# A change to a kernel

A Trainium2 kernel in Tile for eight cores. Each change is traced through the code before it is run; then its result is given, and at the end why.

## The inputs

From the reference program:

~~~python
kernel_name = 'mk_seq_preln_d1_jaxref_r4_b9e82a'
~~~

The reference program's inputs, by name, type and shape, before any split over the cores:

~~~text
L0_attn_qz: bfloat16 [4, 1024, 256]
L0_attn_ternary_factor_u: bfloat16 [1024, 256]
L0_attn_ternary_factor_v: bfloat16 [1024, 256]
L0_ffn_wq: bfloat16 [256, 256]
L0_ffn_wk: bfloat16 [256, 256]
L0_ffn_wv: bfloat16 [256, 256]
L0_ffn_wo: bfloat16 [256, 256]
L0_ffn_w1: bfloat16 [256, 1024]
L0_ffn_w2: bfloat16 [1024, 256]
L0_ffn_w3: bfloat16 [256, 1024]
L0_ffn_attn_norm_w: bfloat16 [256]
L0_ffn_ff_norm_w: bfloat16 [256]
L0_ffn_moe_norm_w: bfloat16 [256]
L0_ffn_router_w: bfloat16 [256, 8]
L0_ffn_ew1: bfloat16 [8, 256, 256]
L0_ffn_ew2: bfloat16 [8, 256, 256]
L0_ffn_ew3: bfloat16 [8, 256, 256]
~~~

## The kernel

This version passes the check below.

~~~python
import ml_dtypes
import numpy as np
import concourse.bass as bass
from concourse import mybir
from concourse.replica_groups import get_cc_xor_peer_info
BF = mybir.dt.bfloat16
F32 = mybir.dt.float32
ACTF = mybir.ActivationFunctionType
OP = mybir.AluOpType
AX = mybir.AxisListType
EPS = 1e-5
NEG = -30000.0
SAFE = (75.0 / (0.25 * 256.0 * 1.03)) ** 2
def input_shard_spec():
    return {
        "L0_attn_qz": (("core_a", "core_b"), None, None),
        "L0_attn_ternary_factor_u": ("hbm", None),
        "L0_attn_ternary_factor_v": ("hbm", None),
    }
def _tables():
    kc = np.zeros((128, 1024), np.float32)
    qc = np.zeros((2, 128, 512), np.float32)
    for i in range(4):
        kc[32 * i + 16, :] = 1.0
        for j in range(4):
            kc[32 * i + 17 + j, 512 + 128 * j : 512 + 128 * (j + 1)] = 1.0
            qc[0, 32 * i + 17 + j, 128 * j : 128 * (j + 1)] = NEG
    mask = np.where(np.arange(128)[None, :] > np.arange(128)[:, None], NEG, 0.0)
    b16 = ml_dtypes.bfloat16
    return kc, qc.astype(b16), mask.astype(b16)
def kernel(tc, ins, outs):
    nc = tc.nc
    out = outs[0]
    x = ins["L0_attn_qz"]
    kc_np, qc_np, mask_np = _tables()
    kc_d = nc.inline_tensor(kc_np[:, 512:1024].astype(ml_dtypes.bfloat16), name="kconst")
    kb_d = nc.inline_tensor(np.ascontiguousarray(kc_np[:, 0:1]), name="kbias")
    qc_d = nc.inline_tensor(qc_np, name="qconst")
    mk_d = nc.inline_tensor(mask_np, name="cmask")
    bones_np = np.kron(np.eye(4), np.ones((32, 32))).astype(np.float32)
    bo_d = nc.inline_tensor(bones_np, name="blockones")
    id_d = nc.inline_tensor(np.eye(128, dtype=np.float32), name="identf32")
    from contextlib import ExitStack
    with ExitStack() as es:
        sb = es.enter_context(tc.sbuf_pool(name="sb", bufs=1))
        wk = es.enter_context(tc.sbuf_pool(name="wk", bufs=4))
        ps_ctx = tc.psum_pool(name="ps", bufs=1)
        ps = ps_ctx.__enter__()
        def psF():
            return ps.tile([128, 1024], F32, name="F", tag="F", bufs=3)
        def psT():
            return ps.tile([128, 8, 128], BF, name="T", tag="F", bufs=3)
        def psT_f32():
            return ps.tile([128, 512], F32, name="Tf", tag="F", bufs=3)
        def psA():
            return ps.tile([128, 512], F32, name="A", tag="A", bufs=1)
        def psB():
            return ps.tile([128, 512], F32, name="B", tag="B", bufs=1)
        half = nc.sync.partition_id() % 2
        xl = sb.tile([128, 8, 256], BF, name="xl")
        xv = x[0].rearrange("(j two p) d -> two p j d", two=2, p=128)
        uf = sb.tile([128, 4, 256], BF, name="uf")
        vf = sb.tile([128, 4, 256], BF, name="vf")
        halfa = nc.scalar.partition_id() % 2
        nc.sync.dma_start(out=xl[:, 0:4, :], in_=xv[bass.ds(half, 1)].rearrange("o p j d -> (o p) j d"))
        xd = nc.scalar.dma_start(out=xl[:, 4:8, :], in_=xv[bass.ds(1 - halfa, 1)].rearrange("o p j d -> (o p) j d"))
        nc.sync.dma_start(out=uf[:], in_=ins["L0_attn_ternary_factor_u"].rearrange("(m p) d -> p m d", p=128))
        nc.scalar.dma_start(out=vf[:], in_=ins["L0_attn_ternary_factor_v"].rearrange("(m p) d -> p m d", p=128))
        recv = sb.tile([128, 8, 256], BF, name="recv")
        gath = sb.tile([128, 7, 4, 256], BF, name="gath")
        ident = sb.tile([128, 128], BF, name="ident")
        nc.vector.memset(ident[:], 0.0)
        nc.gpsimd.affine_select(out=ident[:], in_=ident[:], pattern=[[-1, 128]], compare_op=OP.not_equal,
                                fill=1.0, base=0, channel_multiplier=1)
        tri = sb.tile([128, 128], BF, name="tri")
        nc.gpsimd.memset(tri[:], 3.0e38)
        nc.gpsimd.affine_select(out=tri[:], in_=tri[:], pattern=[[1, 128]], compare_op=OP.is_ge, fill=0.0,
                                base=0, channel_multiplier=-1)
        wqp = sb.tile([128, 2, 16, 32], BF, name="wqp")
        wkp = sb.tile([128, 2, 16, 32], BF, name="wkp")
        mhalf = sb.tile([128, 4], F32, name="mhalf")
        nc.vector.memset(mhalf[:], -0.5)
        def rsqrt(o, i, scale, n):
            nc.gpsimd.tensor_scalar(o, i, scale, EPS, OP.mult, OP.add)
            nc.gpsimd.tensor_tensor(o, o, mhalf[:, 0:n], OP.pow)
        def ln_stats(src, mv):
            st = wk.tile([128, 6], F32, name="bn")
            nc.vector.bn_stats(out=st[:], in_=src)
            nc.vector.bn_aggr(out=mv, in_=st[:])
        def busy(n, out, lhsT, rhs):
            for _ in range(n):
                nc.tensor.matmul(out, lhsT=lhsT, rhs=rhs, start=True, stop=True)
        fTt = sb.tile([128, 2, 2, 512], BF, name="fTt", tag="r12")
        fT = {"u": fTt[:, 0, :, :], "v": fTt[:, 1, :, :]}
        z = sb.tile([128, 8, 256], BF, name="z", tag="r4")
        mv1 = sb.tile([128, 8, 2], F32, name="mv1")
        rs1 = sb.tile([128, 8], F32, name="rs1")
        nm1 = sb.tile([128, 8], F32, name="nm1")
        zT = sb.tile([128, 2, 1024], BF, name="zT", tag="r5")
        table = sb.tile([128, 1], F32, name="table")
        every = {mybir.EngineType.PE, mybir.EngineType.Activation, mybir.EngineType.DVE, mybir.EngineType.Pool}
        with tc.manual_schedule(engines=every):
            nc.scalar.activation(table[:], mhalf[:, 0:1], ACTF.Sigmoid)
            Fw = psF()
            busy(38, Fw[:, 0:128], ident[:], ident[:])
            for nm, src in (("u", uf), ("v", vf)):
                tp = psT()
                for k in range(2):
                    for m in range(4):
                        nc.tensor.transpose(tp[:, 4 * k + m, :], src[:, m, k * 128 : (k + 1) * 128], ident[:])
                nc.scalar.copy(out=fT[nm], in_=tp[:].rearrange("p (k m) s -> p k (m s)", k=2))
            def stats(ts):
                for i in ts:
                    ln_stats(xl[:, i, :], mv1[:, i, :])
            def norm(hh):
                sl = slice(4 * hh, 4 * hh + 4)
                nc.vector.scalar_tensor_tensor(out=nm1[:, sl], in0=mv1[:, sl, 0], scalar=-1.0, in1=rs1[:, sl],
                                               op0=OP.mult, op1=OP.mult)
                for i in range(4):
                    t = 4 * hh + i
                    if i % 2:
                        nc.scalar.activation(z[:, t, :], xl[:, t, :], ACTF.Identity, bias=nm1[:, t : t + 1],
                                             scale=rs1[:, t : t + 1])
                    else:
                        nc.vector.tensor_scalar(z[:, t, :], xl[:, t, :], mv1[:, t, 0:1], rs1[:, t : t + 1],
                                                OP.subtract, OP.mult)
            def turn(hh):
                tp = psT()
                for i in range(4):
                    t = 4 * hh + i
                    for k in range(2):
                        nc.tensor.transpose(tp[:, 4 * k + i, :], z[:, t, k * 128 : (k + 1) * 128], ident[:])
                o, i_ = zT[:, :, hh * 512 : (hh + 1) * 512], tp[:].rearrange("p (k i) s -> p k (i s)", k=2)
                if hh:
                    nc.vector.tensor_copy(o, i_)
                else:
                    nc.scalar.copy(out=o, in_=i_)
            stats(range(4))
            rsqrt(rs1[:, 0:4], mv1[:, 0:4, 1], 1.0, 4)
            Fw = psF()
            busy(14, Fw[:, 0:128], ident[:], ident[:])
            stats((4, 5))
            norm(0)
            turn(0)
            stats((6, 7))
            rsqrt(rs1[:, 4:8], mv1[:, 4:8, 1], 1.0, 4)
            nc.gpsimd.memset(wqp[:], 0.0)
            nc.gpsimd.memset(wkp[:], 0.0)
            UT = sb.tile([128, 4, 1024], BF, name="UT", tag="r1")
            VT = sb.tile([128, 4, 1024], BF, name="VT", tag="r2")
            def proj_half(n):
                for F, nm in ((psA(), "u"), (psB(), "v")):
                    for k in range(2):
                        nc.tensor.matmul(F[:], lhsT=fT[nm][:, k, 0:128], rhs=zT[:, k, n * 512 : (n + 1) * 512],
                                         start=(k == 0), stop=(k == 1))
                    if nm == "u":
                        nc.vector.tensor_copy(UT[:, 0, n * 512 : (n + 1) * 512], F[:])
                    else:
                        nc.scalar.copy(out=VT[:, 0, n * 512 : (n + 1) * 512], in_=F[:])
            norm(1)
            Fw = psF()
            busy(8, Fw[:, 0:128], ident[:], ident[:])
            proj_half(0)
            turn(1)
            proj_half(1)
        def late(ins_):
            tc.add_manual_dep(ins_.ins, xd.ins.name,
                              mybir.DependencyInfo(mybir.DependencyClass.Sync, mybir.DependencyReason.DATA),
                              reason="weights after the tokens")
        def wload(name, k, n, t=None):
            if t is None:
                t = sb.tile([128, k, n], BF, name="w_" + name)
            late(nc.sync.dma_start(out=t[:, :, :], in_=ins["L0_ffn_" + name].rearrange("(k p) n -> p k n", p=128)))
            return t
        wqk = sb.tile([128, 2, 2, 256], BF, name="wqk", tag="r14")
        wq_r = wload("wq", 2, 256, wqk[:, 0, :, :])
        wk_r = wload("wk", 2, 256, wqk[:, 1, :, :])
        wv = wload("wv", 2, 256)
        rw = wload("router_w", 2, 8)
        kc = sb.tile([128, 512], BF, name="kc")
        late(nc.sync.dma_start(out=kc[:], in_=kc_d[:]))
        kb = sb.tile([128, 1], F32, name="kb")
        late(nc.sync.dma_start(out=kb[:], in_=kb_d[:]))
        qc = sb.tile([128, 512], BF, name="qc")
        late(nc.sync.dma_start(out=qc[:], in_=qc_d[bass.ds(half, 1)].rearrange("o p q -> (o p) q")))
        cmask = sb.tile([128, 128], BF, name="cmask")
        late(nc.sync.dma_start(out=cmask[:], in_=mk_d[:]))
        bones = sb.tile([128, 128], F32, name="bones")
        late(nc.sync.dma_start(out=bones[:], in_=bo_d[:]))
        identf = sb.tile([128, 128], F32, name="identf")
        late(nc.sync.dma_start(out=identf[:], in_=id_d[:]))
        wop = sb.tile([128, 4, 256], BF, name="wop")
        nc.gpsimd.memset(wop[:], 0.0)
        wo_v = ins["L0_ffn_wo"].rearrange("(g i d) n -> i d g n", g=4, i=4)
        for i in range(4):
            late(nc.sync.dma_start(out=wop[32 * i : 32 * i + 16, :, :], in_=wo_v[i]))
        nw = {}
        for nm in ("attn_norm_w", "ff_norm_w", "moe_norm_w"):
            t = sb.tile([128, 256], BF, name=nm)
            late(nc.sync.dma_start(out=t[:], in_=ins["L0_ffn_" + nm][:].partition_broadcast(128)))
            nw[nm] = t
        nc.gpsimd.tensor_copy(wqp[:, :, :, 0:16], wq_r.rearrange("p k (h d) -> p k h d", d=16))
        nc.gpsimd.tensor_copy(wkp[:, :, :, 0:16], wk_r.rearrange("p k (h d) -> p k h d", d=16))
        cnt = [0]
        def evict(o, i):
            cnt[0] += 1
            if cnt[0] % 2:
                nc.vector.tensor_copy(o, i)
            else:
                nc.scalar.copy(out=o, in_=i)
        Ut = sb.tile([128, 4, 8, 128], BF, name="Ut", tag="r3")
        Vt = sb.tile([128, 4, 8, 128], BF, name="Vt", tag="r9")
        def proj(dst, nm, hp, eng):
            F = psF()
            for n in range(2):
                for k in range(2):
                    nc.tensor.matmul(F[:, n * 512 : (n + 1) * 512], lhsT=fT[nm][:, k, hp * 128 : (hp + 1) * 128],
                                     rhs=zT[:, k, n * 512 : (n + 1) * 512], start=(k == 0), stop=(k == 1))
            if eng == "a":
                nc.scalar.copy(out=dst[:, hp, :], in_=F[:])
            else:
                nc.vector.tensor_copy(dst[:, hp, :], F[:])
        def projN(dst, nm, hp):
            F = psF()
            for t in range(8):
                for k in range(2):
                    nc.tensor.matmul(F[:, t * 128 : (t + 1) * 128], lhsT=zT[:, k, t * 128 : (t + 1) * 128],
                                     rhs=fT[nm][:, k, hp * 128 : (hp + 1) * 128], start=(k == 0), stop=(k == 1))
            nc.vector.tensor_copy(dst[:, hp, :, :].rearrange("p t r -> p (t r)"), F[:])
        def natT(dst, src, hp):
            nc.sync.dma_start_transpose(out=dst[:, hp, :, :], in_=src[:, hp, :])
        v1T = sb.tile([128, 4, 1024], BF, name="v1T", tag="r7")
        v2T = sb.tile([128, 4, 1024], BF, name="v2T", tag="r8")
        part1 = sb.tile([128, 1024], F32, name="part1", tag="r6")
        pairs = []
        for hp in range(4):
            for ti, th in enumerate((1, 0) if hp else (0, 1)):
                order = (0, 2, 4, 6) if ti == 0 else (4, 6, 0, 2)
                for pos, st in enumerate(order):
                    pairs.append((hp, th, st, ti, pos))
        live, sgT, acc, quad = {}, {}, {}, {}
        DIRECT = (20, len(pairs) - 1)
        def do_F(p, j):
            hp, th, st, ti, pos = pairs[p]
            F = psF()
            for a in range(2):
                nc.tensor.matmul(F[:, a * 512 : (a + 1) * 512],
                                 lhsT=UT[a * 64 : (a + 1) * 64, hp, (st + j) * 128 : (st + j + 1) * 128],
                                 rhs=VT[a * 64 : (a + 1) * 64, hp, th * 512 : (th + 1) * 512],
                                 start=True, stop=True)
            if j == 0:
                if p % 2 == 0:
                    quad[0] = sb.tile([128, 2, 2, 2, 512], BF, name="sg", tag="e%d" % (p // 2 % 3))
                live[p] = quad[0][:, p % 2]
            sg = live[p]
            nc.scalar.activation(sg[:, j].rearrange("p a t -> p (a t)"), F[:], ACTF.Sigmoid, scale=1.0 / 1024.0)
            if j == 1 and p not in DIRECT:
                t = wk.tile([128, 2, 2, 4, 128], BF, name="sgT", tag="sgT", bufs=5)
                nc.sync.dma_start_transpose(out=t[:].rearrange("p u a c s -> p (u a c) s"),
                                            in_=sg.rearrange("p u a t -> p (u a t)"))
                sgT[p] = lambda a, tt: t[:, :, a, tt, :]
        def do_FT(p, j):
            hp, th, st, ti, pos = pairs[p]
            F = psF()
            for c in range(2):
                tt = 2 * j + c
                for a in range(2):
                    nc.tensor.matmul(F[:, a * 512 + c * 256 : a * 512 + (c + 1) * 256],
                                     lhsT=VT[a * 64 : (a + 1) * 64, hp, (th * 4 + tt) * 128 : (th * 4 + tt + 1) * 128],
                                     rhs=UT[a * 64 : (a + 1) * 64, hp, st * 128 : (st + 2) * 128],
                                     start=True, stop=True)
            if j == 0:
                t = wk.tile([128, 2, 2, 512], BF, name="sgD", tag="sgT", bufs=5)
                sgT[p] = lambda a, tt: t[:, tt // 2, a, (tt % 2) * 256 : (tt % 2) * 256 + 256]
                sgT[p, 0] = t
            nc.scalar.activation(sgT[p, 0][:, j, :, :].rearrange("p a n -> p (a n)"), F[:], ACTF.Sigmoid,
                                 scale=1.0 / 1024.0)
        def do_v2(p):
            hp, th, st, ti, pos = pairs[p]
            if pos == 0:
                acc["v2"] = psA()
            A = acc["v2"]
            for j in range(2):
                for a in range(2):
                    nc.tensor.matmul(A[a * 64 : (a + 1) * 64, :], lhsT=Ut[:, hp, st + j, a * 64 : a * 64 + 64],
                                     rhs=live[p][:, j, a, :], start=(pos == 0 and j == 0), stop=(pos == 3 and j == 1))
            if pos == 3:
                nc.vector.tensor_copy(v2T[:, hp, th * 512 : (th + 1) * 512], A[:])
        def do_v1(p):
            hp, th, st, ti, pos = pairs[p]
            if pos % 2 == 0:
                acc["v1"] = psB()
            B = acc["v1"]
            c = (pos % 2) * 256
            for tt in range(4):
                for a in range(2):
                    nc.tensor.matmul(B[a * 64 : (a + 1) * 64, c : c + 256],
                                     lhsT=Vt[:, hp, th * 4 + tt, a * 64 : a * 64 + 64],
                                     rhs=sgT[p](a, tt), start=(tt == 0), stop=(tt == 3))
            if pos % 2:
                c0 = (st // 4) * 512
                if ti == 0:
                    nc.vector.tensor_copy(part1[:, c0 : c0 + 512], B[:])
                else:
                    nc.vector.tensor_tensor(v1T[:, hp, c0 : c0 + 512], B[:], part1[:, c0 : c0 + 512], OP.add)
        Gs = sb.tile([128, 8, 256], BF, name="Gs", tag="r10")
        xg = sb.tile([128, 8, 256], F32, name="xg", tag="r11")
        xr = xg
        x2 = sb.tile([128, 8, 256], F32, name="x2", tag="r1")
        def do_G(t0):
            G = ps.tile([128, 2, 256], F32, name="G", tag="F", bufs=3)
            for i in range(2):
                n = 0
                for src, fac in ((v1T, uf), (v2T, vf)):
                    for hp in range(4):
                        nc.tensor.matmul(G[:, i, :], lhsT=src[:, hp, (t0 + i) * 128 : (t0 + i + 1) * 128],
                                         rhs=fac[:, hp, :], start=(n == 0), stop=(n == 7))
                        n += 1
            sl = slice(t0, t0 + 2)
            if t0 >= 4:
                nc.scalar.activation(Gs[:, sl, :], G[:], ACTF.Copy, scale=1.0 / 1024.0)
            else:
                nc.vector.scalar_tensor_tensor(out=x2[:, sl, :], in0=G[:], scalar=1.0 / 1024.0, in1=xr[:, sl, :],
                                               op0=OP.mult, op1=OP.add)
        def send(q, dst, src):
            for arm in tc.SwitchCoreId([mybir.EngineType.Pool]):
                pr = get_cc_xor_peer_info(arm.logical, 1, node_id_4=arm.node_id_4)
                cc.remote_dma(dst, src, remote_sem=cc.sems[q], pid=pr.peer_pid, routing_id=pr.peer_routing_id,
                              dma_engine_mask=pr.peer_dma_mask)
        flag = sb.tile([128, 1], mybir.dt.int32, name="flag")
        gsum = sb.tile([128, 4], F32, name="gsum")
        gmx = sb.tile([128, 1], F32, name="gmx")
        def bound(st):
            if st < 2:
                for g in (2 * st, 2 * st + 1):
                    gq = psT_f32()
                    for w, wt in enumerate((wqp, wkp)):
                        for k in range(2):
                            wg = wt[:, k, 4 * g : 4 * g + 4, :].rearrange("p h d -> p (h d)")
                            nc.tensor.matmul(gq[:, w * 128 : (w + 1) * 128], lhsT=wg, rhs=wg, start=(k == 0),
                                             stop=(k == 1))
                    gm = wk.tile([128, 128], F32, name="gm", tag="gm", bufs=2)
                    nc.vector.tensor_tensor(gm[:], gq[:, 0:128], bones[:], OP.mult)
                    nc.vector.tensor_tensor(gm[:], gm[:], gq[:, 128:256], OP.mult)
                    nc.vector.tensor_reduce(gsum[:, g : g + 1], gm[:], AX.X, OP.add)
            elif st == 2:
                gq = psT_f32()
                nc.tensor.matmul(gq[:, 0:4], lhsT=bones[:], rhs=gsum[:], start=True, stop=True)
                nc.vector.tensor_reduce(gmx[:], gq[:, 0:4], AX.X, OP.max)
            else:
                gq = psT_f32()
                nc.tensor.matmul(gq[0:1, 0:128], lhsT=gmx[:], rhs=identf[:], start=True, stop=True)
                nc.vector.tensor_reduce(gmx[0:1, :], gq[0:1, 0:128], AX.X, OP.max)
                nc.vector.tensor_scalar(gmx[0:1, :], gmx[0:1, :], SAFE, None, OP.is_le)
                nc.vector.tensor_scalar(flag[0:1, :], gmx[0:1, :], -1.0, 1.0, OP.mult, OP.add)
        LAG = 4
        NP = len(pairs)
        extra = {}
        for hp in range(1, 4):
            b0 = 8 * (hp - 1)
            extra[b0 + 2] = lambda hp=hp: proj(UT, "u", hp, "v")
            extra[b0 + 3] = lambda hp=hp: proj(VT, "v", hp, "v")
            if hp == 2:
                extra[b0 + 5] = lambda hp=hp: natT(Ut, UT, hp)
            else:
                extra[b0 + 5] = lambda hp=hp: projN(Ut, "u", hp)
            extra[b0 + 6] = lambda hp=hp: natT(Vt, VT, hp)
        for st, p in enumerate((25, 26, 27, 28)):
            extra[p] = lambda st=st: bound(st)
        with tc.manual_schedule(engines={mybir.EngineType.PE, mybir.EngineType.SP}):
            for p in range(NP + LAG):
                if p in DIRECT:
                    do_F(p, 0)
                    do_F(p, 1)
                    do_FT(p, 0)
                    do_FT(p, 1)
                elif p < NP:
                    do_F(p, 0)
                    do_F(p, 1)
                if p == 0:
                    projN(Ut, "u", 0)
                if p == 1:
                    projN(Vt, "v", 0)
                if p in extra:
                    extra[p]()
                if p == NP - 1:
                    warm = sb.tile([128, 1], BF, name="warm")
                    nc.scalar.activation(warm[:], live[p][:, 1, 1, 511:512], ACTF.Exp)
                if 1 <= p <= NP:
                    do_v2(p - 1)
                if p >= LAG:
                    do_v1(p - LAG)
                if p == NP - 3 + LAG:
                    do_G(4)
                if p == NP - 2 + LAG:
                    do_G(6)
        ew = {}
        for n, nm in enumerate(("ew1", "ew3", "ew2")):
            t = sb.tile([128, 8, 2, 256], BF, name=nm, tag="e%d" % n)
            for e4 in range(2):
                nc.sync.dma_start(out=t[:, 4 * e4 : 4 * e4 + 4], in_=ins["L0_ffn_" + nm][4 * e4 : 4 * e4 + 4].rearrange(
                    "e (k p) n -> p e k n", p=128))
            ew[nm] = t
        w1 = wload("w1", 2, 1024)
        w3 = wload("w3", 2, 1024)
        w2 = wload("w2", 8, 256)
        cc = es.enter_context(
            tc.collective(replica_groups=[list(range(8))], shared_outs=[recv[:], gath[:]], sems=5)
        )
        unsafe = nc.values_load(flag[0:1, 0:1], engines=[mybir.EngineType.PE, mybir.EngineType.DVE],
                                min_val=0, max_val=1)
        send(1, recv[:, 0:4, :], Gs[:, 4:8, :])
        cc.wait_inc(cc.sems[1], 16, acquire=[recv[:, 0:4, :]])
        z2 = sb.tile([128, 8, 256], BF, name="z2", tag="r4")
        z2f = sb.tile([128, 4, 256], F32, name="z2f", tag="r6")
        z2l = sb.tile([128, 4, 256], BF, name="z2l", tag="r13")
        mv2 = sb.tile([128, 8, 2], F32, name="mv2")
        rs2 = sb.tile([128, 8], F32, name="rs2")
        nm2 = sb.tile([128, 8], F32, name="nm2")
        xz = sb.tile([128, 4, 256], F32, name="xz", tag="r7")
        def ln2_stats(t0):
            sl = slice(t0, t0 + 2)
            for t in (t0, t0 + 1):
                ln_stats(x2[:, t, :], mv2[:, t, :])
            rsqrt(rs2[:, sl], mv2[:, sl, 1], 1.0, 2)
        def ln2_z(t0, act):
            sl = slice(t0, t0 + 2)
            if act:
                nc.vector.scalar_tensor_tensor(out=nm2[:, sl], in0=mv2[:, sl, 0], scalar=-1.0, in1=rs2[:, sl],
                                               op0=OP.mult, op1=OP.mult)
            for t in (t0, t0 + 1):
                if act:
                    nc.scalar.activation(z2[:, t, :], x2[:, t, :], ACTF.Identity, bias=nm2[:, t : t + 1],
                                         scale=rs2[:, t : t + 1])
                else:
                    nc.vector.tensor_scalar(z2[:, t, :], x2[:, t, :], mv2[:, t, 0:1], rs2[:, t : t + 1],
                                            OP.subtract, OP.mult)
        every = {mybir.EngineType.PE, mybir.EngineType.DVE, mybir.EngineType.Activation, mybir.EngineType.Pool}
        with tc.manual_schedule(engines=every):
            for t0 in (0, 2):
                nc.vector.tensor_tensor(xr[:, t0 : t0 + 2, :], xl[:, t0 : t0 + 2, :], recv[:, t0 : t0 + 2, :], OP.add)
                do_G(t0)
                if not t0:
                    ln2_stats(0)
        ps_ctx.__exit__(None, None, None)
        ps = es.enter_context(tc.psum_pool(name="ps2", bufs=1, reuse_waits="tile"))
        def psS():
            return ps.tile([128, 2, 512], F32, name="S", tag="S", bufs=2)
        hn = [0]
        def tagH():
            hn[0] += 1
            return "H%d" % (hn[0] % 2)
        def psH(tag=None):
            return ps.tile([128, 512], F32, name="H", tag=tag or tagH(), bufs=1)
        def psT(tag=None):
            return ps.tile([128, 8, 128], BF, name="T", tag=tag or tagH(), bufs=1)
        def psA():
            return ps.tile([128, 512], F32, name="A", tag="A", bufs=1)
        def psB():
            return ps.tile([128, 512], F32, name="B", tag="B", bufs=1)
        z2o = sb.tile([128, 2, 512], BF, name="z2o", tag="r5")
        z2s = (z2o[:], recv[:, 4:8, :].rearrange("p j d -> p (j d)").rearrange("p (k s) -> p k s", k=2))
        z2lT = sb.tile([128, 2, 512], BF, name="z2lT", tag="r14")
        KT = sb.tile([128, 4, 1024], BF, name="KT", tag="r2")
        QT = sb.tile([128, 4, 512], BF, name="QT", tag="r12")
        vp = sb.tile([128, 8, 16, 32], BF, name="vp", tag="r9")
        nc.gpsimd.memset(vp[:], 1.0)
        def ln2_T(t0, eng):
            tp = psT()
            for i in range(2):
                for k in range(2):
                    nc.tensor.transpose(tp[:, 2 * k + i, :], z2[:, t0 + i, k * 128 : (k + 1) * 128], ident[:])
            o, i_ = z2o[:, :, t0 * 128 : (t0 + 2) * 128], tp[:, 0:4, :].rearrange("p (k i) s -> p k (i s)", k=2)
            if eng:
                nc.scalar.copy(out=o, in_=i_)
            else:
                nc.vector.tensor_copy(o, i_)
        def ln2_f(t0):
            sl = slice(t0, t0 + 2)
            nc.vector.scalar_tensor_tensor(out=nm2[:, sl], in0=mv2[:, sl, 0], scalar=-1.0, in1=rs2[:, sl],
                                           op0=OP.mult, op1=OP.mult)
            for t in (t0, t0 + 1):
                nc.scalar.activation(z2f[:, t, :], x2[:, t, :], ACTF.Identity, bias=nm2[:, t : t + 1],
                                     scale=rs2[:, t : t + 1])
        def ln2_low(t0):
            for t in (t0, t0 + 1):
                nc.gpsimd.tensor_tensor(z2l[:, t, :], z2f[:, t, :], z2[:, t, :], OP.subtract)
        def ln2_xz():
            for t in range(4):
                nc.gpsimd.tensor_tensor(xz[:, t, :], x2[:, t, :], z2f[:, t, :], OP.add)
        def heads(wt, hh, g2, put):
            F = psS()
            for n in range(2):
                g = 2 * g2 + n
                for k in range(2):
                    nc.tensor.matmul(F[:, n, :], lhsT=wt[:, k, 4 * g : 4 * g + 4, :].rearrange("p h d -> p (h d)"),
                                     rhs=z2s[hh][:, k, :], start=(k == 0), stop=(k == 1))
            put(slice(2 * g2, 2 * g2 + 2), F)
        def put_q(gs, F):
            nc.vector.tensor_tensor(QT[:, gs, :], F[:], qc[:].unsqueeze(1).to_broadcast([128, 2, 512]), OP.add)
        def put_k0(gs, F):
            nc.scalar.activation(KT[:, gs, 0:512], F[:], ACTF.Identity, bias=kb[:])
        def put_k1(gs, F):
            nc.vector.tensor_tensor(KT[:, gs, 512:1024], F[:], kc[:].unsqueeze(1).to_broadcast([128, 2, 512]), OP.add)
        def vproj(t0):
            F = psS()
            for i in range(4):
                for k in range(2):
                    nc.tensor.matmul(F[:, i // 2, (i % 2) * 256 : (i % 2) * 256 + 256],
                                     lhsT=z2s[t0 // 4][:, k, i * 128 : (i + 1) * 128],
                                     rhs=wv[:, k, :], start=(k == 0), stop=(k == 1))
            nc.scalar.copy(out=vp[:, t0 : t0 + 4, :, 0:16], in_=F[:].rearrange("p b (i h d) -> p (b i) h d", i=2, d=16))
        def lowT():
            tp = psT()
            for k in range(2):
                for i in range(4):
                    nc.tensor.transpose(tp[:, 4 * k + i, :], z2l[:, i, k * 128 : (k + 1) * 128], ident[:])
            nc.vector.tensor_copy(z2lT[:], tp[:].rearrange("p (k i) s -> p k (i s)", k=2))
        gbc = sb.tile([128, 8, 512], BF, name="gbc", tag="r8")
        gateb = sb.tile([128, 4, 8], BF, name="gateb")
        def router():
            lg = psH()
            for i in range(4):
                n = 0
                for src in (z2o, z2lT):
                    for k in range(2):
                        nc.tensor.matmul(lg[:, i * 8 : (i + 1) * 8], lhsT=src[:, k, i * 128 : (i + 1) * 128], rhs=rw[:, k, :],
                                         start=(n == 0), stop=(n == 3))
                        n += 1
            lgv = lg[:, 0:32].rearrange("p (i e) -> p i e", e=8)
            lmax = sb.tile([128, 4], F32, name="lmax")
            nc.vector.tensor_reduce(lmax[:], lgv, AX.X, OP.max)
            ev = sb.tile([128, 4, 8], F32, name="ev")
            nc.vector.tensor_tensor(ev[:], lgv, lmax[:].unsqueeze(2).to_broadcast([128, 4, 8]), OP.subtract)
            nc.scalar.activation(ev[:], ev[:], ACTF.Exp)
            esum = sb.tile([128, 4], F32, name="esum")
            nc.vector.tensor_reduce(esum[:], ev[:], AX.X, OP.add)
            nc.vector.reciprocal(esum[:], esum[:])
            top = sb.tile([128, 4, 8], F32, name="top")
            rep = sb.tile([128, 4, 8], F32, name="rep")
            for i in range(4):
                nc.vector.max(out=top[:, i, :], in_=ev[:, i, :])
            nc.vector.memset(top[:, :, 2:8], -5.0)
            for i in range(4):
                nc.vector.match_replace(out=rep[:, i, :], in_to_replace=top[:, i, :], in_values=ev[:, i, :], imm_value=0.0)
            gate = sb.tile([128, 4, 8], F32, name="gate")
            nc.vector.tensor_tensor(gate[:], ev[:], rep[:], OP.subtract)
            nc.vector.tensor_tensor(gateb[:], gate[:], esum[:].unsqueeze(2).to_broadcast([128, 4, 8]), OP.mult)
        def gates():
            for q in range(4):
                gp = psS()
                for u in range(2):
                    e = 2 * q + u
                    for i in range(4):
                        nc.tensor.matmul(gp[:, u, i * 128 : (i + 1) * 128],
                                         lhsT=gateb[:, i, e : e + 1].to_broadcast([128, 128]),
                                         rhs=ident[:], start=True, stop=True)
                if q % 2:
                    nc.vector.tensor_scalar(gbc[:, 2 * q : 2 * q + 2, :], gp[:], 0.5, None, OP.mult)
                else:
                    nc.scalar.activation(gbc[:, 2 * q : 2 * q + 2, :], gp[:], ACTF.Copy, scale=0.5)
        def row_maxima():
            mx = wk.tile([128, 4, 16], F32, name="mx", tag="mx", bufs=1)
            mpad = wk.tile([128, 16, 32], BF, name="mpad", tag="mpad", bufs=1)
            nc.vector.memset(mpad[:], 0.0)
            for j in range(4):
                n = (j + 1) * 128
                for g in range(4):
                    keys = KT[:, g, :].rearrange("p (w k) -> p w k", w=2)
                    F = [psS() for _ in range(2 if j < 2 else 4)]
                    for i in range(4):
                        rows = slice(32 * i, 32 * i + 32)
                        q = QT[rows, g, j * 128 : n]
                        if j < 2:
                            nc.tensor.matmul(F[i // 2][:, i % 2, 0 : 2 * n].rearrange("p (w k) -> p w k", w=2), lhsT=q,
                                             rhs=keys[rows, :, 0:n], start=True, stop=True, tile_position=(32 * i, 0))
                        else:
                            for w in range(2):
                                nc.tensor.matmul(F[i][:, w, 0:n], lhsT=q, rhs=keys[rows, w, 0:n],
                                                 start=True, stop=True, tile_position=(32 * i, 0))
                        if j < 2 and i % 2:
                            v = F[i // 2][:, :, j * 128 : n]
                            nc.vector.tensor_tensor(v, v, cmask[:].unsqueeze(1).to_broadcast([128, 2, 128]), OP.add)
                            nc.vector.tensor_reduce(mx[:, j, 4 * g + i - 1 : 4 * g + i + 1], F[i // 2][:, :, 0 : 2 * n],
                                                    AX.X, OP.max)
                        elif j >= 2:
                            v = F[i][:, 0, j * 128 : n]
                            nc.vector.tensor_tensor(v, v, cmask[:], OP.add)
                            nc.vector.tensor_reduce(mx[:, j, 4 * g + i : 4 * g + i + 1], F[i][:, :, 0:n], AX.XY, OP.max)
                nc.vector.tensor_scalar(mpad[:, :, 16], mx[:, j, :], -1.0, None, OP.mult)
                tp = psT()
                for g in range(4):
                    nc.tensor.transpose(tp[:, g, :], mpad[:, 4 * g : 4 * g + 4, :].rearrange("p h d -> p (h d)"), ident[:])
                nc.vector.tensor_tensor(QT[:, :, j * 128 : (j + 1) * 128], QT[:, :, j * 128 : (j + 1) * 128],
                                        tp[:, 0:4, :], OP.add)
        oT = sb.tile([128, 4, 512], BF, name="oT", tag="r10")
        pvs, Ps = {}, {}
        def att_S(st, pairwise=False):
            F = [psS() for _ in range(2)]
            rows = ((0, 1), (2, 3)) if pairwise else ((0, 1, 2, 3),)
            for w, (g, j, q0, n, off, _, _), i4 in (
                [(w, b, i4) for i4 in rows for w in range(2) for b in st]
            ):
                if True:
                    kt = 4 * w + j
                    for i in i4:
                        nc.tensor.matmul(F[i // 2][:, i % 2, w * 256 + off : w * 256 + off + n],
                                         lhsT=KT[32 * i : 32 * i + 32, g, kt * 128 : (kt + 1) * 128],
                                         rhs=QT[32 * i : 32 * i + 32, g, q0 : q0 + n],
                                         start=True, stop=True, tile_position=(32 * i, 0))
            P = wk.tile([128, 4, 2, 256], BF, name="P", tag="sgT", bufs=5)
            for i in range(2):
                nc.scalar.activation(P[:, 2 * i : 2 * i + 2, :, :].rearrange("p i w n -> p (i w n)"),
                                     F[i][:].rearrange("p i n -> p (i n)"), ACTF.Exp, scale=0.25)
            Ps[st] = P
        def att_mask(st):
            P = Ps[st]
            offs = [off for g, j, q0, n, off, _, _ in st if q0 == 128 * j]
            if len(offs) == 2:
                v = P[:, :, 0, :].rearrange("p i (o n) -> p i o n", o=2)
                nc.vector.tensor_tensor(v, v, tri[:].unsqueeze(1).unsqueeze(1).to_broadcast([128, 4, 2, 128]), OP.min)
            elif offs:
                v = P[:, :, 0, offs[0] : offs[0] + 128]
                nc.vector.tensor_tensor(v, v, tri[:].unsqueeze(1).to_broadcast([128, 4, 128]), OP.min)
        def att_PV(st):
            P = Ps.pop(st)
            for g, j, q0, n, off, acc, col in st:
                new = acc not in pvs
                if new:
                    pvs[acc] = psB() if acc == "0b" else psA()
                for w in (1, 0):
                    kt = 4 * w + j
                    for i in range(4):
                        nc.tensor.matmul(pvs[acc][32 * i : 32 * i + 32, col : col + n], lhsT=vp[:, kt, 4 * g + i, :],
                                         rhs=P[:, i, w, off : off + n], start=(new and w == 1), stop=True,
                                         tile_position=(0, 32 * i), skip_group_check=True)
        pTs = {}
        def norm_a(acc, width):
            pT = wk.tile([128, 16, 32], F32, name="pT", tag="pT", bufs=2)
            nc.vector.transpose(pT[:, 0 : width // 32, :].rearrange("p c r -> p (c r)"), pvs[acc][:, 0:width])
            pTs[acc] = pT
        def norm_b(acc, parts):
            n = parts[-1][2] + parts[-1][3]
            pT = pTs.pop(acc)[:, 0 : n // 32, :]
            rc = wk.tile([128, 16], F32, name="rc", tag="rc", bufs=2)
            nc.vector.reciprocal(rc[:, 0 : n // 32], pT[:, :, 16])
            oN = wk.tile([128, 16, 32], BF, name="oN", tag="oN", bufs=2)
            nc.vector.tensor_tensor(oN[:, 0 : n // 32, :], pT,
                                    rc[:, 0 : n // 32].unsqueeze(2).to_broadcast([128, n // 32, 32]), OP.mult)
            oNf = oN[:].rearrange("p c r -> p (c r)")
            for g, q0, c, w in parts:
                nc.vector.transpose(oT[:, g, q0 : q0 + w], oNf[:, c : c + w])
        def rms_scale(src, pre=1.0):
            junk = wk.tile([128, 256], BF, name="junk", tag="junk", bufs=2)
            ss = wk.tile([128, 1], F32, name="ss", tag="ss", bufs=4)
            nc.scalar.activation(junk[:], src, ACTF.Square, scale=pre, accum_out=ss[:])
            rs = wk.tile([128, 1], F32, name="rs", tag="rs", bufs=4)
            rsqrt(rs[:], ss[:], 1.0 / 256.0, 1)
            return rs
        def mm_glu(H, wt, rhs, nm):
            n = 512 // nm
            for m in range(nm):
                for k in range(2):
                    nc.tensor.matmul(H[:, m * n : (m + 1) * n], lhsT=wt(k, m), rhs=rhs(k), start=(k == 0), stop=(k == 1))
        def glu_a(H, wa, rhs, nm):
            mm_glu(H, wa, rhs, nm)
            n = 512 // nm
            th_ = wk.tile([128, nm, n], BF, name="th_", tag="th_", bufs=3)
            nc.scalar.activation(th_[:].rearrange("p m n -> p (m n)"), H, ACTF.Tanh, scale=0.5)
            am = wk.tile([128, nm, n], BF, name="am", tag="am", bufs=3)
            nc.vector.scalar_tensor_tensor(out=am[:], in0=th_[:], scalar=1.0,
                                           in1=H.rearrange("p (m n) -> p m n", m=nm), op0=OP.add, op1=OP.mult)
            return am
        def glu_b(H, wb, rhs, dst, nm, am, staged=False):
            mm_glu(H, wb, rhs, nm)
            if staged:
                h3 = wk.tile([128, 512], BF, name="h3", tag="h3", bufs=2)
                nc.scalar.copy(out=h3[:], in_=H)
                H = h3[:]
            nc.vector.tensor_tensor(dst, am[:], H.rearrange("p (m n) -> p m n", m=nm), OP.mult)
        base = sb.tile([128, 4, 256], F32, name="base", tag="r11")
        hb = sb.tile([128, 4, 256], BF, name="hb", tag="r13")
        hT = sb.tile([128, 2, 512], BF, name="hT", tag="r14")
        fg = sb.tile([128, 8, 512], BF, name="fg", tag="r3")
        ob = sb.tile([128, 4, 256], BF, name="ob")
        ams, g2s, mos, mss = {}, {}, {}, {}
        def exp_a(hf, e):
            q0 = 256 * hf
            ams[hf, e] = glu_a(psH("H0")[:], lambda k, m: ew["ew1"][:, e, k, m * 128 : (m + 1) * 128],
                               lambda k: z2o[:, k, q0 : q0 + 256], 2)
        def exp_b(hf, e):
            q0 = 256 * hf
            gg = wk.tile([128, 2, 256], BF, name="gg", tag="gg", bufs=3)
            glu_b(psH("H1")[:], lambda k, m: ew["ew3"][:, e, k, m * 128 : (m + 1) * 128],
                  lambda k: z2o[:, k, q0 : q0 + 256], gg[:], 2, ams.pop((hf, e)))
            g2 = wk.tile([128, 2, 256], BF, name="g2", tag="g2", bufs=3)
            nc.gpsimd.tensor_tensor(g2[:], gg[:], gbc[:, e : e + 1, q0 : q0 + 256].to_broadcast([128, 2, 256]), OP.mult)
            g2s[hf, e] = g2
        def exp_O(hf, e):
            if e == 0:
                mos[0] = psB()
            mo, g2 = mos[0], g2s.pop((hf, e))
            for m in range(2):
                for i in range(2):
                    nc.tensor.matmul(mo[:, i * 256 : (i + 1) * 256], lhsT=g2[:, m, i * 128 : (i + 1) * 128],
                                     rhs=ew["ew2"][:, e, m, :], start=(e == 0 and m == 0 and i == 0),
                                     stop=(e == 7 and m == 1), skip_group_check=True)
        def moe_copy(hf):
            ms = wk.tile([128, 2, 256], F32, name="ms", tag="ms", bufs=1)
            nc.vector.tensor_copy(ms[:].rearrange("p i n -> p (i n)"), mos[0][:])
            mss[hf] = ms
        def moe_ss(hf):
            mss[hf, "rs"] = [rms_scale(mss[hf][:, i, :]) for i in range(2)]
        def moe_out(hf):
            for i in range(2):
                t = 2 * hf + i
                nc.scalar.activation(base[:, t, :], mss[hf][:, i, :], ACTF.Copy, scale=mss[hf, "rs"][i][:])
                nc.gpsimd.tensor_tensor(base[:, t, :], base[:, t, :], nw["moe_norm_w"][:], OP.mult)
                nc.gpsimd.tensor_tensor(base[:, t, :], base[:, t, :], xz[:, t, :], OP.add)
        def dense_a(t):
            ao = psH()[:, 0:256]
            for g in range(4):
                nc.tensor.matmul(ao, lhsT=oT[:, g, t * 128 : (t + 1) * 128], rhs=wop[:, g, :],
                                 start=(g == 0), stop=(g == 3))
            rs = rms_scale(ao)
            tm = wk.tile([128, 256], F32, name="tm", tag="tm", bufs=2)
            nc.vector.tensor_tensor(tm[:], ao, nw["attn_norm_w"][:], OP.mult)
            nc.vector.scalar_tensor_tensor(out=hb[:, t, :], in0=tm[:], scalar=rs[:], in1=z2f[:, t, :],
                                           op0=OP.mult, op1=OP.add)
            nc.vector.scalar_tensor_tensor(out=base[:, t, :], in0=tm[:], scalar=rs[:], in1=base[:, t, :],
                                           op0=OP.mult, op1=OP.add)
        def dense_t(t, tag=None):
            tp = psT(tag)
            for k in range(2):
                nc.tensor.transpose(tp[:, k, :], hb[:, t, k * 128 : (k + 1) * 128], ident[:])
            if tag:
                nc.vector.tensor_copy(hT[:, :, t * 128 : (t + 1) * 128], tp[:, 0:2, :])
            else:
                nc.scalar.copy(out=hT[:, :, t * 128 : (t + 1) * 128], in_=tp[:, 0:2, :])
        tl = {}
        def tail_a(t, u, H):
            c0 = 4 * u * 128
            mm_glu(H, lambda k, m: w1[:, k, c0 + m * 128 : c0 + (m + 1) * 128],
                   lambda k: hT[:, k, t * 128 : (t + 1) * 128], 4)
            th_ = wk.tile([128, 512], BF, name="th_", tag="th_", bufs=3)
            nc.scalar.activation(th_[:], H, ACTF.Tanh, scale=0.5)
            tl["th", t, u] = th_
        def tail_am(t, u, H):
            am = wk.tile([128, 512], BF, name="am", tag="am", bufs=3)
            nc.vector.scalar_tensor_tensor(out=am[:], in0=tl["th", t, u][:], scalar=1.0, in1=H, op0=OP.add, op1=OP.mult)
            tl["am", t, u] = am
        def tail_b(t, u, H):
            c0 = 4 * u * 128
            mm_glu(H, lambda k, m: w3[:, k, c0 + m * 128 : c0 + (m + 1) * 128],
                   lambda k: hT[:, k, t * 128 : (t + 1) * 128], 4)
            h3 = wk.tile([128, 512], BF, name="h3", tag="h3", bufs=2)
            nc.scalar.copy(out=h3[:], in_=H)
            tl["h3", t, u] = h3
        def tail_mul(t, u):
            nc.vector.tensor_tensor(fg[:, 4 * u : 4 * u + 4, t * 128 : (t + 1) * 128],
                                    tl["am", t, u][:].rearrange("p (m n) -> p m n", m=4),
                                    tl["h3", t, u][:].rearrange("p (m n) -> p m n", m=4), OP.mult)
        def dense_h(t, u, wide=False):
            c0 = 4 * u * 128
            H = psS() if wide else None
            H = (H[:, 0, :], H[:, 1, :]) if wide else (psH("H0")[:], psH("H1")[:])
            am = glu_a(H[0], lambda k, m: w1[:, k, c0 + m * 128 : c0 + (m + 1) * 128],
                       lambda k: hT[:, k, t * 128 : (t + 1) * 128], 4)
            glu_b(H[1], lambda k, m: w3[:, k, c0 + m * 128 : c0 + (m + 1) * 128],
                  lambda k: hT[:, k, t * 128 : (t + 1) * 128], fg[:, 4 * u : 4 * u + 4, t * 128 : (t + 1) * 128], 4, am, True)
        def dense_o(t, tag=None):
            fo = psH(tag)[:, 0:256]
            for m in range(8):
                nc.tensor.matmul(fo, lhsT=fg[:, m, t * 128 : (t + 1) * 128], rhs=w2[:, m, :],
                                 start=(m == 0), stop=(m == 7))
            rs = rms_scale(fo, 0.5)
            tm = wk.tile([128, 256], F32, name="tm", tag="tm", bufs=2)
            nc.vector.tensor_tensor(tm[:], fo, ffh[:], OP.mult)
            nc.vector.scalar_tensor_tensor(out=ob[:, t, :], in0=tm[:], scalar=rs[:], in1=base[:, t, :],
                                           op0=OP.mult, op1=OP.add)
        ffh = sb.tile([128, 256], F32, name="ffh")
        nc.gpsimd.tensor_scalar(ffh[:], nw["ff_norm_w"][:], 0.5, None, OP.mult)
        ov = out.rearrange("b (j two p) d -> b two p j d", two=2, p=128)
        ot = out.rearrange("b (j two p) d -> j two p b d", two=2, p=128)
        def gather(hf, a, b, q):
            sl = slice(2 * hf + a, 2 * hf + b)
            sem = cc.sems[2 + q]
            for arm in tc.SwitchCoreId([mybir.EngineType.Pool]):
                r = arm.logical % 8
                if r:
                    pr = get_cc_xor_peer_info(arm.logical, r, node_id_4=arm.node_id_4)
                    cc.remote_dma(gath[:, r - 1, sl, :], ob[:, sl, :], remote_sem=sem, pid=pr.peer_pid,
                                  routing_id=pr.peer_routing_id, dma_engine_mask=pr.peer_dma_mask)
                else:
                    n = sum(get_cc_xor_peer_info(arm.logical, q, node_id_4=arm.node_id_4).peer_dma_mask.bit_count()
                            for q in range(1, 8))
                    cc.wait_inc(sem, n, acquire=[gath[:, :, sl, :]])
        ex = [(hf, e) for hf in (1, 0) for e in range(8)]
        every = {mybir.EngineType.PE, mybir.EngineType.DVE, mybir.EngineType.Activation, mybir.EngineType.Pool}
        with tc.manual_schedule(engines=every):
            Fw = psS()
            busy(14, Fw[:, 0, :], ident[:], wv[:].rearrange("p k n -> p (k n)"))
            ln2_z(0, False)
            ln2_T(0, True)
            busy(8, Fw[:, 0, :], ident[:], wv[:].rearrange("p k n -> p (k n)"))
            ln2_stats(2)
            ln2_f(0)
            ln2_z(2, False)
            ln2_T(2, True)
            busy(2, Fw[:, 0, :], ident[:], wv[:].rearrange("p k n -> p (k n)"))
            ln2_f(2)
        send(0, recv[:, 4:8, :].rearrange("p j d -> p (j d)"), z2o[:].rearrange("p k s -> p (k s)"))
        cc.wait_inc(cc.sems[0], 16, acquire=[recv[:, 4:8, :]])
        with tc.manual_schedule(engines=every):
            ln2_low(0)
            ln2_low(2)
            ln2_xz()
            heads(wqp, 0, 0, put_q)
            heads(wkp, 0, 0, put_k0)
            heads(wqp, 0, 1, put_q)
            heads(wkp, 0, 1, put_k0)
            lowT()
            vproj(0)
            heads(wkp, 1, 0, put_k1)
            heads(wkp, 1, 1, put_k1)
            router()
            vproj(4)
            Fw = psS()
            busy(9, Fw[:, 0, :], ident[:], wv[:].rearrange("p k n -> p (k n)"))
        with tc.If(unsafe):
            row_maxima()
        steps, ends = [], {}
        for gp in range(2):
            for u in range(2):
                for j in range(3):
                    steps.append(((2 * gp + u, j, 256, 256, 0, "3%d" % gp, 256 * u),))
            steps.append(tuple((2 * gp + u, 3, 384, 128, 128 * u, "3%d" % gp, 256 * u + 128) for u in range(2)))
            ends[len(steps) - 1] = ("3%d" % gp, 512, [(2 * gp + u, 256, 256 * u, 256) for u in range(2)])
        for g in range(4):
            steps.append(tuple((g, j, 128, 128, 128 * j, "1", 128 * g) for j in range(2)))
        ends[len(steps) - 1] = ("1", 512, [(g, 128, 128 * g, 128) for g in range(4)])
        for gp in range(2):
            acc = "0" + "ab"[gp]
            steps.append(tuple((2 * gp + u, 0, 0, 128, 128 * u, acc, 128 * u) for u in range(2)))
            ends[len(steps) - 1] = (acc, 256, [(2 * gp + u, 0, 128 * u, 128) for u in range(2)])
        NS = len(steps)
        mid = {n: [] for n in range(NS + 1)}
        post = {n: [] for n in range(NS + 1)}
        for u in range(16):
            mid[u + 2].append(lambda u=u: exp_O(*ex[u]))
        for hf, u in ((1, 7), (0, 15)):
            post[u + 2].append(lambda hf=hf: moe_copy(hf))
            post[u + 3].append(lambda hf=hf: moe_ss(hf))
            post[u + 4].append(lambda hf=hf: moe_out(hf))
        mid[16] += [lambda: dense_a(2), lambda: dense_a(3)]
        mid[17] += [lambda: dense_t(2), lambda: dense_t(3), lambda: dense_h(2, 0)]
        mid[18] += [lambda: dense_h(2, 1), lambda: dense_h(3, 0)]
        mid[19] += [lambda: dense_h(3, 1), lambda: dense_o(2)]
        pe = {mybir.EngineType.PE}
        nb = [None]
        def att(rng):
            for n in rng:
                if n < 16:
                    exp_a(*ex[n])
                if nb[0]:
                    norm_b(nb[0][0], nb[0][2])
                    nb[0] = None
                if n < NS:
                    att_S(steps[n], n >= 16)
                for f in mid[n]:
                    f()
                if n:
                    att_PV(steps[n - 1])
                if n < 16:
                    exp_b(*ex[n])
                if n - 1 in ends:
                    nb[0] = ends[n - 1]
                    norm_a(nb[0][0], nb[0][1])
                if n < NS:
                    att_mask(steps[n])
                for f in post[n]:
                    f()
        gates()
        att(range(NS + 1))
        if True:
            norm_b(nb[0][0], nb[0][2])
            dense_a(1)
            Fw = psS()
            with tc.manual_schedule(engines=pe):
                dense_o(3)
                busy(10, Fw[:, 0, 0:128], ident[:], ob[:, 2, 0:128])
                dense_a(0)
        gather(1, 0, 2, 0)
        with tc.manual_schedule(engines=every):
            busy(6, Fw[:, 0, 0:128], ident[:], hb[:, 1, 0:128])
            dense_t(1)
            busy(6, Fw[:, 0, 0:128], ident[:], hb[:, 1, 0:128])
            H10 = (psH("H0")[:], psH("H1")[:])
            tail_a(1, 0, H10[0])
            dense_t(0, "A")
            tail_am(1, 0, H10[0])
            tail_b(1, 0, H10[1])
            tail_mul(1, 0)
            H11 = (psS()[:, 0, :], psS()[:, 0, :])
            H00 = (psB()[:], psH("H1")[:])
            H01 = (psH("H0")[:], psS()[:, 0, :])
            tail_a(1, 1, H11[0])
            tail_a(0, 0, H00[0])
            tail_am(1, 1, H11[0])
            tail_b(1, 1, H11[1])
            tail_am(0, 0, H00[0])
            tail_a(0, 1, H01[0])
            tail_mul(1, 1)
            tail_am(0, 1, H01[0])
            tail_b(0, 0, H00[1])
            tail_b(0, 1, H01[1])
            tail_mul(0, 0)
            tail_mul(0, 1)
            dense_o(1, "B")
        gather(0, 1, 2, 1)
        if True:
            dense_o(0, "A")
        gather(0, 0, 1, 2)
        is0 = nc.sync.partition_id() == 0
        with tc.If(is0):
            for t in (2, 3, 1, 0):
                nc.sync.dma_start(out=ov[0, 0][:, t, :], in_=ob[:, t, :])
                nc.sync.dma_start(out=ot[t, 1], in_=gath[:, 0:7:2, t, :])
                nc.sync.dma_start(out=ot[t, 0][:, 1:4, :], in_=gath[:, 1:6:2, t, :])
~~~

## The check

Each version is built for the chip and then run in the instruction-level simulator with its race detector on. The run must end, and the outputs must be finite and agree with the reference within bounds. A version can fail by a data race, a semaphore race, a deadlock, NaN or inf, wrong values, a read of memory that it has not written, or a refusal by the build. The simulator fills memory that was never written with NaN and refuses most reads of bytes that still belong to an earlier tile. Tile gives a tile its slot at its first write; tiles of one tag take their slots in the order in which the code first writes them, while other ready work may be reordered; a deadlock over slots is found when the kernel is built.

## Change 1, to the kernel above

~~~diff
--- before.py
+++ after.py
@@ -855,7 +855,7 @@
         mid[16] += [lambda: dense_a(2), lambda: dense_a(3)]
         mid[17] += [lambda: dense_t(2), lambda: dense_t(3), lambda: dense_h(2, 0)]
         mid[18] += [lambda: dense_h(2, 1), lambda: dense_h(3, 0)]
-        mid[19] += [lambda: dense_h(3, 1), lambda: dense_o(2)]
+        mid[19] += [lambda: dense_h(3, 1), lambda: dense_a(1), lambda: dense_o(2)]
         pe = {mybir.EngineType.PE}
         nb = [None]
         def att(rng):
@@ -884,7 +884,6 @@
         att(range(NS + 1))
         if True:
             norm_b(nb[0][0], nb[0][2])
-            dense_a(1)
             Fw = psS()
             with tc.manual_schedule(engines=pe):
                 dense_o(3)
~~~

### Trace

1. Hunk 1 adds `dense_a(1)` to `mid[19]`, between `dense_h(3, 1)` and `dense_o(2)`. It touches one PSUM tile from `psH()` (tags H0/H1), the wk tags junk, ss, rs and tm, reads `oT[:, g, 128:256]`, `wop`, `z2f[:, 1, :]` and `base[:, 1, :]`, and writes `hb[:, 1, :]` and `base[:, 1, :]`. Hunk 2 removes the same call after `att(...)` and `norm_b`. No shape or semaphore line changes.

2. Place of the new call. `steps` gets, for each gp, 2*3 + 1 = 7 entries, so 14; then 4 for acc "1" (indices 14 to 17); then 2 for "0a" and "0b" (18, 19). NS = 20 and `att` runs n = 0..20. One trip runs `exp_a`, the pending `norm_b`, `att_S`, `mid[n]`, `att_PV(steps[n - 1])`, `exp_b`, `norm_a`, `att_mask`, and `post[n]` last. The call therefore now runs in trip 19, ahead of `post[19]`.

3. Is `oT` for query tile 1 complete there? `ends[17]` is acc "1" with parts `(g, 128, 128 * g, 128)` for g = 0..3. In trip 18, `att_PV(steps[17])` finishes the accumulator and `norm_a` runs since n - 1 = 17. In trip 19 `norm_b(nb[0][0], nb[0][2])` comes before `mid`, and its transposes write `oT[:, g, 128:256]` for every g. That covers all four matmuls of `ao`, so the attention operand is written first.

4. PSUM and tags. `dense_h(3, 1)` takes "H0" and "H1" by name; `dense_a(1)` and then `dense_o(2)` take alternating tags through `tagH()`. Each tile's readers (Square on ScalarE, the multiply on VectorE) are issued inside the same helper, so each slot's release depends only on work already traced. The tags `tm` with 2 and `ss`, `rs` with 4 slots have all readers in the helper too. No cycle over slots appears. `ao` occupies 256 fp32, half a bank.

5. `z2f[:, 1, :]` is written by `ln2_f(0)` long before, and `wop` by its memset and its loads. `hb[:, 1, :]` is next read by `busy(6, ...)` and `dense_t(1)` after the loop, so the earlier write serves them. These operands are the same as before, and legal for their engines.

6. Who writes `base[:, 1, :]` before `dense_a(1)` reads it as `in1=base[:, t, :]`? The writer is `moe_out(hf)`, with `t = 2 * hf + i`; tiles 0 and 1 belong to hf = 0. The loop `for hf, u in ((1, 7), (0, 15))` places: for u = 7, copy at `post[9]`, ss at `post[10]`, out at `post[11]`; for u = 15, copy at `post[17]`, ss at `post[18]`, out at `post[19]`. So hf = 1 fills `base[:, 2:4, :]` in trip 11, and hf = 0 fills `base[:, 0:2, :]` only at the end of trip 19. `mid[19]` precedes `post[19]` in that trip. Before the change the call followed the whole of `att`, after `post[19]`.

7. Could the scheduler move `moe_out(0)` ahead? Dependencies follow traced order: the read of `base[:, 1, :]` is traced first, so the ScalarE Copy in `moe_out(0)` must wait for it as a write after a read. No schedule puts the write first.

8. What do those bytes hold? `base` is [128, 4, 256] fp32 under tag "r11", one slot, shared with `xg` ([128, 8, 256] fp32). It took the slot at its first write, in trip 11, which touched rows 2 and 3, bytes 2048 to 4095. Row 1 is bytes 1024 to 2047, last written as `xg[:, 1, :]` by `nc.vector.tensor_tensor(xr[:, t0 : t0 + 2, :], ...)` at t0 = 0. The `scalar_tensor_tensor` in `dense_a(1)` thus reads, as `base`, bytes that still belong to `xg`. The check refuses such a read.

9. Later effect, were the read allowed: `moe_out(0)` rewrites `base[:, 1, :]` whole with the expert sum plus `xz`, losing the attention term that `dense_o(1)` needs. That would give finite wrong values, but only after the read of step 8.

10. Forecast: the stale read in trip 19 is certain on every schedule and is met before any output is compared. The slot and PSUM order closed without a fault. The failure expected is a read of another tile's bytes.

Verdict before the run: it reads memory that it has not written, or goes out of bounds (chance of passing: 2 in 100).

### Result

The version read memory that it had not written, or went out of bounds.

~~~text
concourse.bass_interp.WorkerFailure: Worker process crashed during simulation: 1 (exit code 1), 2 (exit code 1), 3 (exit code 1), 4 (exit code 1), 5 (exit code 1), 6 (exit code 1), 7 (exit code 1), 8 (exit code 1)
Worker 1 raised RuntimeError: Attempt to read data for sbuf tensor base_1943 (id: 133) accessed memory that's potentially conflicting with
- xg_339 (line 307, id: 52)
(The other workers' errors are in this exception's `raised`, and on stderr.)
~~~

## Trying a fix

Steps 6 and 8 found this fault: the message's `base_1943` is the `base[:, 1, :]` operand of `dense_a(1)` in `mid[19]`, and `xg_339` is the earlier holder of tag "r11". A repair must trace `moe_out(0)` before `mid[19]`; `post[18]`, after `moe_ss(0)`, keeps the moved call in place.

~~~diff
--- before.py
+++ after.py
@@ -852,5 +852,5 @@
             post[u + 2].append(lambda hf=hf: moe_copy(hf))
             post[u + 3].append(lambda hf=hf: moe_ss(hf))
-            post[u + 4].append(lambda hf=hf: moe_out(hf))
+            post[u + 3].append(lambda hf=hf: moe_out(hf))
         mid[16] += [lambda: dense_a(2), lambda: dense_a(3)]
         mid[17] += [lambda: dense_t(2), lambda: dense_t(3), lambda: dense_h(2, 0)]
~~~

`moe_out(0)` now fills `base[:, 0:2, :]` in trip 18, so `dense_a(1)` adds onto written rows and nothing overwrites its attention term. `moe_out(1)` moves to trip 10, where `xz` is long traced and the readers of `xg` are done. Both `rs` tiles of `moe_ss` are consumed at once, so its 4 slots suffice. The H0/H1 alternation keeps its total count. A slot order across the automatically scheduled loop is the remaining small risk. Chance of passing: 93 in 100.

The patched version passed the check.

The run confirms that with `moe_out(0)` in `post[18]` the read meets filled rows; the patched version was not run on a chip. This cures the fault and keeps all of the change. "must trace `moe_out(0)` before `mid[19]`" is too strong: inside `mid[19]`, ahead of `dense_a(1)`, would also do. The shared line moves `moe_out(1)` too, which the fault did not need, and gives up one trip between `moe_ss` and `moe_out`.

## Why change 1 failed

The deciding rule, that most reads of bytes that still belong to an earlier tile are refused, is the checker's and is stated with the check. A write to some rows of a tile that has taken over a slot does not fill its other rows. Before the change the call followed all of `att`, so `post[19]` protected it.

A chip would be harmed too (not run): by the code `dense_a(1)` would add to stale `xg` data, then `moe_out(0)` would overwrite the row and drop the attention term.

The trace in hindsight. The forecast was right. Step 6 decided it by the order of the lists, and step 8 by whose bytes lay there. One clause of step 4 is too broad: the two `rs` tiles of `moe_ss(0)` are read by `moe_out(0)`, outside the helper that makes them. In the failing version the four `rs` slots still hold them beside those of `dense_a(1)` and `dense_o(2)`, so its conclusion stands. Recounted: 14 + 4 + 2 = 20 steps, and `ends[17]` is normalised in trip 19 before `mid`.

Step 9, the overwritten attention term, was not run. The patched version lacks that fault, because there `moe_out(0)` precedes `dense_a(1)`. Its pass, with `dense_a(1)` in the same place, bears out the `oT` order of step 3 in the simulator only, and the slot order of step 4 when the kernel is built.

To carry over. When a call moves earlier in a hand-ordered schedule of `mid` and `post` lists, find for each slice it reads or accumulates into the list entry that first writes it. Check single rows of a tile that shares a tag slot, since a write to other rows does not fill them.
